# A change to a kernel

A Trainium2 kernel in raw Bass for eight cores. Each change is traced through the code before it is run; then its result is given, and at the end why.

## The inputs

From the reference program:

~~~python
kernel_name = 'mk_prb_d1_jaxref_1024_69aaa1'
~~~

The reference program's inputs, by name, type and shape, before any split over the cores:

~~~text
L0_attn_inputs: float32 [8, 8192, 1024]
L0_attn_ln1_g: float32 [1024]
L0_attn_ln1_b: float32 [1024]
L0_attn_ln2_g: float32 [1024]
L0_attn_ln2_b: float32 [1024]
L0_attn_tm_mix_k: float32 [1024]
L0_attn_tm_mix_v: float32 [1024]
L0_attn_tm_mix_r: float32 [1024]
L0_attn_tm_Wk: float32 [1024, 1024]
L0_attn_tm_Wv: float32 [1024, 1024]
L0_attn_tm_Wr: float32 [1024, 1024]
L0_attn_time_decay: float32 [1024]
L0_attn_time_first: float32 [1024]
L0_attn_Wo: float32 [1024, 1024]
L0_attn_cm_mix_k: float32 [1024]
L0_attn_cm_mix_r: float32 [1024]
L0_attn_cm_Wk: float32 [1024, 4096]
L0_attn_cm_Wv: float32 [4096, 1024]
L0_attn_cm_Wr: float32 [1024, 1024]
L0_ffn_W1: float32 [4096, 1024]
L0_ffn_b1: float32 [4096]
L0_ffn_W2: float32 [1024, 4096]
L0_ffn_b2: float32 [1024]
~~~

## The kernel

This version passes the check below. Parts that the changes do not touch are left out, as marked.

~~~python
# ... lines 1 to 4 stand in the diff
import concourse.bass as bass
import concourse.mybir as mybir
from concourse.bass_utils import run_bass_kernel_spmd
F32 = mybir.dt.float32
BF16 = mybir.dt.bfloat16
I8 = mybir.dt.int8
AF = mybir.ActivationFunctionType
ALU = mybir.AluOpType
AX = mybir.AxisListType.X
E = 1024
FF = 4096
EC = E // 128
FC = FF // 128
NT = 512
T_TOTAL = 8192
N_CORES = 8
LN0_EPS = 1e-5
LN_EPS = 1e-3
ENGS = ("tensor", "vector", "scalar", "sync", "gpsimd")
LAG = 4
# ... lines 25 to 30 stand in the diff
    def __init__(self):
        self.ops = {k: [] for k in ENGS}
        self.count = defaultdict(int)
        self.seen = {k: defaultdict(int) for k in ENGS}
    def put(self, eng, fn, waits=(), sem="own", by=1):
        ws = []
        for tok in waits:
# ... lines 38 to 43 left out
        if sem == "own":
            sem = self.OWN.get(eng)
        if sem is not None:
            self.count[sem] += by
        self.ops[eng].append((ws, fn, sem, by))
        return (sem, self.count[sem]) if sem is not None else None
class Lanes:
    def __init__(self):
        self.pos = 0.0
        self.budget = 0.0
        self.lanes = []
        self.paced = None
    def start(self, prio, gen):
        lane = [prio, gen, 0.0]
        self.lanes.append(lane)
        self.lanes.sort(key=lambda x: x[0])
        return lane
# ... lines 61 to 80 left out
    def drain(self, lane, until=lambda: False):
        while lane in self.lanes and not until():
            ahead = next((x for x in self.lanes if x is not lane and x[0] < lane[0]), None)
            got = self.step(ahead if ahead is not None else lane)
            if got is not None and got > 0:
                self.budget -= got
        self.budget = max(self.budget, -3000.0)
    def pace(self, gen, every):
        self.paced = [gen, every, self.pos]
    def pace_out(self):
        if self.paced is not None:
            for _ in self.paced[0]:
                pass
            self.paced = None
# ... lines 95 to 102 left out
def build_program(t_total=T_TOTAL):
    n_tiles = t_total // NT
    nc = bass.Bass("TRN2", target_bir_lowering=False, dynamic_dma_scratch_size=4096)
    xS = nc.dram_tensor("xS", [n_tiles, 128, EC * NT], F32, kind="ExternalInput").ap()
# ... lines 107 to 109 left out
    ROWS = {"wkvr": 8, "wo": 4, "cwr": 8, "cwk": 16, "cwv": 16, "w1t": 16, "w2t": 16}
    COLS = {"wkvr": 3072, "wo": 2048, "cwr": 1024, "cwk": 2048, "cwv": 2048,
            "w1t": 2048, "w2t": 2048}
    wdram, zdram = {}, {}
    for w in ROWS:
        wdram[w] = nc.dram_tensor(w, [ROWS[w] * 128, COLS[w]], F32, kind="ExternalInput").ap()
        zdram[w] = nc.dram_tensor("z" + w, [ROWS[w] * 128, COLS[w]], BF16, kind="Internal").ap()
# ... lines 117 to 129 stand in the diff
    ones_f = S("ones_f", [128, 128])
    cst = {e: S(f"cst{i}", [128, 1]) for i, e in
           enumerate((LN0_EPS, LN_EPS, LN0_EPS * LN_EPS, 1.0))}
    for val, t in cst.items():
# ... lines 134 to 140 stand in the diff
    x = S("x", [128, EC * NT])
    xn = [S(f"xn{i}", [128, EC * NT], BF16) for i in range(2)]
    xk = S("xk", [128, EC * NT], BF16)
    xv = S("xv", [128, EC * NT], BF16)
    xr = S("xr", [128, EC * NT], BF16)
    xk2 = S("xk2", [128, EC * NT], BF16)
# ... lines 147 to 165 stand in the diff
    ringA = [S(f"ra{i}", [128, 3072], BF16) for i in range(2)]
    ringB = [S(f"rb{i}", [128, 2048], BF16) for i in range(NB_RING)]
    ringC = [S(f"rc{i}", [128, 1024], BF16) for i in range(2)]
    tin = [ringB[NB_EARLY + i].bitcast(F32) for i in range(3)]
# ... lines 170 to 176 stand in the diff
                + ["XN0", "XN1"] + [f"RL{i}" for i in range(3)] + [f"RS{i}" for i in range(3)]
                + ["XC0", "XC1", "TI0", "TI1", "TI2", "TO0", "TO1"])
    sems = {nm: enter(nc.semaphore("sem_" + nm)) for nm in semnames}
    st = Streams()
    ln = Lanes()
    def DVE(fn, *waits):
        return st.put("vector", fn, waits)
    def ACT(fn, *waits):
        return st.put("scalar", fn, waits)
    def PE(fn, waits=(), inc=True):
        return st.put("tensor", fn, waits, sem="own" if inc else None)
    def dma(eng, sem, out, in_, *waits):
        return st.put(eng, lambda e: e.dma_start(out=out, in_=in_), waits, sem=sem, by=16)
    def ck(t, c):
        return t[:, c * NT:(c + 1) * NT]
    def pair(t, p):
        return t[:, p * 2 * NT:(p + 1) * 2 * NT].rearrange("q (c n) -> q c n", c=2)
    def twice(t):
# ... lines 195 to 211 stand in the diff
            self.name, self.slots, self.n, self.at = name, slots, len(slots), 0
            self.free = [[] for _ in slots]
    rA, rB, rC = Ring("A", ringA), Ring("B", ringB), Ring("C", ringC)
# ... lines 215 to 233 stand in the diff
        ring.at += 1
# ... lines 235 to 240 stand in the diff
        unit[2].free[unit[3]] = [tok]
    def block(bank, slot, col, rhs, start, stop, *waits):
        w = list(waits)
        if start:
            w += bank_free[bank]
        tok = None
        for k in range(8):
            tok = PE(lambda t, k=k: t.matmul(pb[bank][:], slot[:, col + k * 128:col + (k + 1) * 128],
                                             rhs[k], start=start and k == 0, stop=stop and k == 7),
                     w if k == 0 else (), inc=k == 7)
        return tok
    short = {"banks": [2, 3, 4, 5, 6, 7], "at": 0}
    def short_bank():
        bk = short["banks"][short["at"] % len(short["banks"])]
        short["at"] += 1
        return bk
    xn_st = {}
# ... lines 258 to 266 stand in the diff
        t4 = DVE(lambda v: v.tensor_add(TT[:, 0, 0:NT], TT[:, 0, 0:NT], TT[:, 0, NT:2 * NT]), t3)
        yield 750.0
        yield -2500.0
        bk = short_bank()
# ... lines 271 to 283 stand in the diff
        for p in range(4):
            s = ACT(lambda s_, p=p: s_.activation(out=sq[:].rearrange("q a n -> q (a n)")[:, p * 1024:(p + 1) * 1024],
                                                  in_=x[:, p * 1024:(p + 1) * 1024], func=AF.Square), d[p], t5)
        yield -4500.0
        bk2 = short_bank()
        sqv = sq[:].rearrange("q a n -> q (a n)")
        for c in range(EC):
            t6 = PE(lambda t, c=c: t.matmul(pb[bk2][:], ones_bf[:], ck(sqv, c), start=c == 0, stop=c == EC - 1),
                    [s, *bank_free[bk2]] if c == 0 else (), inc=c == EC - 1)
# ... lines 293 to 299 stand in the diff
        ACT(lambda s_: s_.activation(out=R0[:], in_=R0[:], func=AF.Exp, scale=-0.5), a1)
        tk[f"rstd{j}"] = ACT(lambda s_: s_.activation(out=R01[:], in_=R01[:], func=AF.Exp, scale=-0.5), a2)
# ... lines 302 to 308 stand in the diff
        a0 = ACT(lambda s: s.copy(out=h[:, :, 0:1], in_=last[:, 2 * p:2 * p + 2].unsqueeze(2)),
                 hp_free[i], tk["init"], tk["const"])
        for c in range(2):
            a1 = ACT(lambda s, c=c: s.activation(out=h[:, c, 1:NT + 1], in_=src[:, c, :], func=AF.Identity,
                                                 scale=cv[gname][:, 2 * p + c:2 * p + c + 1],
                                                 bias=cv[bname][:, 2 * p + c:2 * p + c + 1]), src_tok)
        a2 = ACT(lambda s: s.copy(out=last[:, 2 * p:2 * p + 2].unsqueeze(2), in_=h[:, :, NT:NT + 1]), a0, a1)
        return h, i, a2
    def mix(h, i, ready, p, outs, first):
        tc = TT[:, 2, :].rearrange("q (c n) -> q c n", c=2)
        t = DVE(lambda v: v.tensor_sub(tc, h[:, :, 1:NT + 1], h[:, :, 0:NT]), ready,
                tk.get("mixed"))
        yield 1300.0
        for mname, dst in outs:
            for c in range(2):
                m = DVE(lambda v, c=c, mname=mname, dst=dst: v.scalar_tensor_tensor(
                    out=ck(dst, 2 * p + c), in0=tc[:, c, :], scalar=cv[mname][:, 2 * p + c:2 * p + c + 1],
                    in1=h[:, c, 0:NT], op0=ALU.mult, op1=ALU.add), t, *first)
# ... lines 327 to 369 stand in the diff
        free2 = [tk.get("cwk_done"), tk.get("cwr_done"), tk.get("w1_done")]
# ... lines 371 to 383 stand in the diff
            elif p == 0:
                yield -2000.0
# ... lines 386 to 441 stand in the diff
        toks = []
        prev = wkv_lanes[-1] if wkv_lanes else None
        if prev is not None:
            ln.drain(prev, lambda: wk.get("banks") == wk["begun"])
        for i, (bk, src) in enumerate(((5, xk), (6, xv), (7, xr))):
            toks.append(block(bk, unit[0], i * 1024, [ck(src, k) for k in range(8)], True, True,
                              unit[1], tk[f"mix{t}"]))
            ln.advance(BLOCK_NS)
        release(unit, toks[-1])
        tk["kvr_done"] = toks[-1]
        def run():
            for cost in wkv(t, g, 5, 6, 7, *toks):
                yield cost
        if prev is not None and prev in ln.lanes:
            ln.drain(prev)
        wk["begun"] = (t, g)
        wkv_lanes.append(ln.start(1, run()))
    ro_free = [None] * 3
# ... lines 460 to 468 left out
        row, half = n // 2, n % 2
        tok = dma("gpsimd", f"TI{i}", tin[i][:], wdram[w][row * 128:(row + 1) * 128, half * 1024:(half + 1) * 1024],
                  ti_free[i])
        return i, tok
    def tern_blocks(w):
        ahead = [tern_load(w, 0), tern_load(w, 1)]
        for n in range(32):
            if n + 2 < 32:
                ahead.append(tern_load(w, n + 2))
            yield n, ahead.pop(0)
    def tern_sum(w, base):
        for n, (i, tok) in tern_blocks(w):
            o = n % 2
            xc_free[o] = ti_free[i] = tk["acc"] = ACT(
                lambda s, i=i, o=o, n=n: s.activation(out=tout[o][:], in_=tin[i][:], func=AF.Abs,
# ... lines 484 to 504 stand in the diff
            row, half = n // 2, n % 2
# ... lines 506 to 512 stand in the diff
    res_tok = {}
    def w1_stage(f):
        short["banks"], short["at"] = [2, 3, 4, 5, 6, 7], 0
        unit = None
        for m in range(FC):
            if m % 2 == 0:
                unit = fetch("w1t", m // 2)
            bk = short_bank()
            tok = block(bk, unit[0], (m % 2) * 1024, [ck(xk2, k) for k in range(8)], True, True,
                        unit[1], tk[f"xnf{f}"])
            if m % 2:
                release(unit, tok)
            gel[m] = ACT(lambda s, m=m, bk=bk: s.activation(out=ck(big, m), in_=pb[bk][:], func=AF.Gelu,
                                                            bias=cv["b1f"][:, m:m + 1]), tok, *big_free[m // 8])
            bank_free[bk] = [gel[m]]
            ln.advance(BLOCK_NS)
        tk["w1_done"] = tok
# ... lines 530 to 539 left out
        unit = None
# ... lines 541 to 564 left out
    def wo_stage(t):
        short["banks"], short["at"] = [2, 3, 4, 5, 6, 7], 0
        cur = xn[t % 2]
        unit = None
        ev = None
        for c in range(EC):
            if c % 2 == 0:
                unit = fetch("wo", c // 2)
            bk = short_bank()
            tok = block(bk, unit[0], (c % 2) * 1024, [ck(att, k) for k in range(8)], True, True, unit[1], tk["att"])
            if c % 2:
                release(unit, tok)
            ev = DVE(lambda v, c=c, bk=bk: v.tensor_add(ck(cur, c), ck(cur, c), pb[bk][:]), tok, xn_st[t])
            bank_free[bk] = [ev]
# ... lines 579 to 602 stand in the diff
    def cwk_block(m, unit):
        bk = short_bank()
        tok = block(bk, unit[0], (m % 2) * 1024, [ck(xk2, k) for k in range(8)], True, True, unit[1], tk["mix2"])
        if m % 2:
            release(unit, tok)
        i = m % 2
        a1 = ACT(lambda s, i=i, bk=bk: s.activation(out=RC[i][:], in_=pb[bk][:], func=AF.Relu), tok, rl_free[i])
        bank_free[bk] = [a1]
        sqr[m] = ACT(lambda s, i=i, m=m: s.activation(out=ck(big, m), in_=RC[i][:], func=AF.Square), a1,
                     *big_free[m // 8])
# ... lines 613 to 631 stand in the diff
                    unit[1], sqr[8 * q + 7])
        if q % 2:
            release(unit, tok)
        if c == EC - 1:
            big_free[q] = [tok]
# ... lines 637 to 736 stand in the diff
            load_xnf(f + 1)
        w2_stage(f)
    st.put("gpsimd", lambda g: g.engine_nop(),
           [(f"RS{r}", st.count[f"RS{r}"]) for r in range(3)], sem=None)
    with nc.Block() as blk:
        def realize(name):
            def body(eng):
                for ws, fn, sem, by in st.ops[name]:
# ... lines 745 to 747 left out
                    if sem is not None:
# ... lines 749 to 766 left out
def _vec_layout(v):
    n = v.shape[0] // 128
    return np.ascontiguousarray(v.reshape(n, 128).T)
def _x_stream(x2d, t_total=T_TOTAL):
    n_tiles = t_total // NT
# ... lines 772 to 774 left out
    n_tiles = t_total // NT
# ... lines 776 to 778 left out
def _prep_weights(inp):
    f32 = lambda a: np.asarray(a, dtype=np.float32)
    kvr = [_blocks(f32(inp[k]), 8, 8) for k in ("L0_attn_tm_Wk", "L0_attn_tm_Wv", "L0_attn_tm_Wr")]
    return {
# ... lines 783 to 786 left out
        "w1t": _pairs(_blocks(f32(inp["L0_ffn_W1"]).T, 8, 32)),
        "cwv": _halves(_blocks(f32(inp["L0_attn_cm_Wv"]), 32, 8)),
        "w2t": _halves(_blocks(f32(inp["L0_ffn_W2"]).T, 32, 8)),
    }
def _prep_vecs(inp):
    names = {"g1": "L0_attn_ln1_g", "b1v": "L0_attn_ln1_b", "g2": "L0_attn_ln2_g", "b2v": "L0_attn_ln2_b",
# ... lines 793 to 799 stand in the diff
    L0_attn_tm_Wv, L0_attn_tm_Wr, L0_attn_time_decay, L0_attn_time_first,
    L0_attn_Wo, L0_attn_cm_mix_k, L0_attn_cm_mix_r, L0_attn_cm_Wk,
    L0_attn_cm_Wv, L0_attn_cm_Wr, L0_ffn_W1, L0_ffn_b1, L0_ffn_W2, L0_ffn_b2,
):
    x = np.asarray(L0_attn_inputs, dtype=np.float32)
    B, T, E_ = x.shape
    assert (T, E_) == (T_TOTAL, E) and B == N_CORES
    inp = dict(
        L0_attn_tm_Wk=L0_attn_tm_Wk, L0_attn_tm_Wv=L0_attn_tm_Wv,
        L0_attn_tm_Wr=L0_attn_tm_Wr, L0_attn_Wo=L0_attn_Wo,
        L0_attn_cm_Wr=L0_attn_cm_Wr, L0_attn_cm_Wk=L0_attn_cm_Wk,
        L0_attn_cm_Wv=L0_attn_cm_Wv, L0_ffn_W1=L0_ffn_W1, L0_ffn_W2=L0_ffn_W2,
        L0_attn_ln1_g=L0_attn_ln1_g, L0_attn_ln1_b=L0_attn_ln1_b,
# ... lines 813 to 820 left out
    vecs = _prep_vecs(inp)
# ... lines 822 to 833 left out
~~~

## The check

Each version is built for the chip and then run in the instruction-level simulator with its race detector on. The run must end, and the outputs must be finite and agree with the reference within bounds. A version can fail by a data race, a semaphore race, a deadlock, NaN or inf, wrong values, a read of memory that it has not written, or a refusal by the build. The simulator fills memory that was never written with NaN and refuses most reads of bytes that still belong to an earlier tile.

## Change 1, to the kernel above

~~~diff
--- before.py
+++ after.py
@@ -1,4 +1,3 @@
-import itertools
 import numpy as np
 from collections import defaultdict
 from contextlib import ExitStack
@@ -25,6 +24,8 @@
 NB_RING = 7
 NB_EARLY = 4
 BLOCK_NS = 1740.0
+SUM_NS = 3700.0
+WRITE_NS = 6000.0
 N_CASTS = 8 + 2 + 8 + 8
 class Streams:
     OWN = {"tensor": "T", "vector": "V", "scalar": "S"}
@@ -117,13 +118,17 @@
     VEC = {"g1": EC, "b1v": EC, "g2": EC, "b2v": EC, "mk": EC, "mv": EC,
            "mr": EC, "cmk": EC, "cmr": EC, "td": EC, "tf": EC, "b2f": EC,
            "b1f": FC}
-    vdram = {v: nc.dram_tensor(v, [128, n], F32, kind="ExternalInput").ap()
-             for v, n in VEC.items()}
+    n_vec = sum(VEC.values())
+    vdram = nc.dram_tensor("vecs", [128, n_vec], F32, kind="ExternalInput").ap()
     ctx = ExitStack()
     enter = ctx.enter_context
     def S(name, shape, dt=F32):
         return enter(nc.sbuf_tensor(name, shape, dt))
-    cv = {v: S("c_" + v, [128, n]) for v, n in VEC.items()}
+    vecs = S("vecs_s", [128, n_vec])
+    cv, at = {}, 0
+    for v, n in VEC.items():
+        cv[v] = vecs[:, at:at + n]
+        at += n
     wdec = S("wdec", [128, EC])
     cuw = S("cuw", [128, EC])
     ones_bf = S("ones_bf", [128, 128], BF16)
@@ -134,7 +139,7 @@
         nc.const_aps.register(F32, val, t[:])
     hlast = S("hlast", [128, EC], BF16)
     h2last = S("h2last", [128, EC], BF16)
-    carry = S("carry", [128, EC, 3])
+    carry = S("carry", [128, EC, 5])
     acc = S("acc", [128, 64])
     tsum = S("tsum", [128, 2])
     inv = S("inv", [128, 2])
@@ -147,19 +152,18 @@
     xr2 = S("xr2", [128, EC * NT], BF16)
     att = S("att", [128, EC * NT], BF16)
     big = S("big", [128, FC * NT], BF16)
-    W3 = S("W3", [128, 3, NT + 1])
-    E3 = S("E3", [128, 3, NT])
-    AB = S("AB", [128, 2, NT])
+    W4 = S("W4", [128, 4, NT + 1])
+    SS = S("SS", [128, 2, NT])
+    ND = S("ND", [128, 2, NT])
     ER = S("ER", [128, NT])
+    GG = S("GG", [128, EC // 2 * NT], BF16)
     TT = S("TT", [128, 3, 2 * NT])
     sq = TT.bitcast(BF16)
     hp = [S(f"hp{i}", [128, 2, NT + 1], BF16) for i in range(2)]
-    M0 = S("M0", [128, NT])
+    MM = S("MM", [128, NT])
     R0 = S("R0", [128, NT])
     R01 = S("R01", [128, NT])
-    M2 = S("M2", [128, NT])
     R2 = S("R2", [128, NT])
-    VT = S("VT", [128, NT])
     RC = [S(f"RC{i}", [128, NT]) for i in range(2)]
     RO = [S(f"RO{i}", [128, NT]) for i in range(3)]
     XC = [S(f"XC{i}", [128, NT]) for i in range(2)]
@@ -170,7 +174,7 @@
     tq = [ringB[NB_EARLY + i].bitcast(I8) for i in range(3)]
     tout = [t.bitcast(BF16) for t in XC]
     pb = [enter(nc.psum_tensor(f"pb{i}", [128, NT], F32)) for i in range(8)]
-    semnames = (["T", "V", "S", "CONST", "X", "XNF"]
+    semnames = (["T", "V", "S", "CONST", "X", "XP0", "XP1", "XP2", "XP3", "XNF"]
                 + [f"A{i}" for i in range(2)] + [f"B{i}" for i in range(NB_RING)]
                 + [f"C{i}" for i in range(2)]
                 + [f"Z{n}" for n in range(N_CASTS)]
@@ -195,17 +199,16 @@
         return t[:].unsqueeze(1).broadcast_to([128, 2, NT])
     tk = {}
     bank_free = [[] for _ in range(8)]
-    for v in VEC:
-        dma("sync", "CONST", cv[v][:], vdram[v])
-    tk["const"] = ("CONST", st.count["CONST"])
-    tk["x0"] = dma("gpsimd", "X", x[:], xS[0])
+    tk["const"] = dma("scalar", "CONST", vecs[:], vdram)
+    x_in = {0: [dma("sync", f"XP{p}", x[:, p * 1024:(p + 1) * 1024], xS[0][:, p * 1024:(p + 1) * 1024])
+                for p in range(4)]}
     for t, val in [(ones_bf, 1.0), (ones_f, 1.0), (hlast, 0.0), (h2last, 0.0), (carry, 0.0)] + \
             [(t, v) for v, t in cst.items()]:
         z = DVE(lambda v, t=t, val=val: v.memset(t[:], val))
     tk["init"] = DVE(lambda v: v.memset(carry[:, :, 0:1], -1.0e38), z)
-    a = ACT(lambda s: s.activation(out=wdec[:], in_=cv["td"][:], func=AF.Exp), tk["const"], tk["init"])
+    a = ACT(lambda s: s.activation(out=wdec[:], in_=cv["td"], func=AF.Exp), tk["const"], tk["init"])
     tk["wd0"] = DVE(lambda v: v.tensor_scalar_mul(out=wdec[:], in0=wdec[:], scalar1=-1.0), a)
-    a = DVE(lambda v: v.tensor_add(cuw[:], wdec[:], cv["tf"][:]), tk["wd0"], tk["const"])
+    a = DVE(lambda v: v.tensor_add(cuw[:], wdec[:], cv["tf"]), tk["wd0"], tk["const"])
     tk["cuw"] = ACT(lambda s: s.activation(out=cuw[:], in_=cuw[:], func=AF.Exp), a)
     class Ring:
         def __init__(self, name, slots):
@@ -215,19 +218,17 @@
     rB.n = NB_EARLY
     RING = {"wkvr": rA, "cwr": rC}
     zready = {}
-    def cast(n, parts):
+    def cast(n, *after):
+        parts = CASTS[n]
         for w, lo, hi in parts:
             rows = slice(lo * 128, hi * 128)
-            tok = dma("gpsimd", f"Z{n}", zdram[w][rows, :], wdram[w][rows, :])
+            tok = dma("gpsimd", f"Z{n}", zdram[w][rows, :], wdram[w][rows, :], *after)
         for w, lo, hi in parts:
             for row in range(lo, hi):
                 zready[(w, row)] = [tok]
     CASTS = ([[("wkvr", i, i + 1)] for i in range(8)] + [[("wo", 2 * i, 2 * i + 2)] for i in range(2)]
              + [[("cwk", 2 * i, 2 * i + 2)] for i in range(8)]
              + [[("cwr", i, i + 1), ("cwv", 2 * i, 2 * i + 2)] for i in range(8)])
-    def casts(lo, hi):
-        for n in range(lo, hi):
-            cast(n, CASTS[n])
     def fetch(w, row):
         ring = RING.get(w, rB)
         i = ring.at % ring.n
@@ -235,6 +236,7 @@
         slot = ring.slots[i]
         rows = slice(row * 128, (row + 1) * 128)
         sem = f"{ring.name}{i}"
+        assert len(zready[(w, row)]) == (2 if w in ("w1t", "w2t") else 1)
         ready = dma("sync", sem, slot[:], zdram[w][rows, :], *ring.free[i], *zready[(w, row)])
         return slot, ready, ring, i
     def release(unit, tok):
@@ -258,9 +260,10 @@
     big_free = [[] for _ in range(4)]
     def ln0_stats(j):
         a0, b0 = TT[:, 0, :], TT[:, 1, :]
-        t1 = DVE(lambda v: v.tensor_add(a0, x[:, 0:1024], x[:, 1024:2048]), tk[f"x{j}"], tk.get("sq_free"))
+        t1 = DVE(lambda v: v.tensor_add(a0, x[:, 0:1024], x[:, 1024:2048]), *x_in[j][:2],
+                 tk.get("sq_free"))
         yield 1220.0
-        t2 = DVE(lambda v: v.tensor_add(b0, x[:, 2048:3072], x[:, 3072:4096]))
+        t2 = DVE(lambda v: v.tensor_add(b0, x[:, 2048:3072], x[:, 3072:4096]), *x_in[j][2:])
         yield 1220.0
         t3 = DVE(lambda v: v.tensor_add(a0, a0, b0), t1, t2)
         yield 1300.0
@@ -271,13 +274,13 @@
         t5 = PE(lambda t: t.matmul(pb[bk][:], ones_f[:], TT[:, 0, 0:NT], start=True, stop=True),
                 [t4, *bank_free[bk]])
         ln.pos += 900.0
-        m0 = ACT(lambda s: s.activation(out=M0[:], in_=pb[bk][:], func=AF.Copy, scale=1.0 / E),
-                 t5, tk.get("d_done"))
+        m0 = ACT(lambda s: s.activation(out=MM[:], in_=pb[bk][:], func=AF.Copy, scale=1.0 / E),
+                 t5, tk.get("d_done"), tk.get("ln2_done"))
         bank_free[bk] = [m0]
         yield -2500.0
         d = []
         for p in range(4):
-            d.append(DVE(lambda v, p=p: v.tensor_sub(pair(x, p), pair(x, p), twice(M0)), m0))
+            d.append(DVE(lambda v, p=p: v.tensor_sub(pair(x, p), pair(x, p), twice(MM)), m0))
             yield 1220.0
         tk["d_done"] = d[-1]
         s = None
@@ -293,7 +296,7 @@
         ln.pos += BLOCK_NS
         tk["sq_free"] = t6
         a1 = ACT(lambda s_: s_.activation(out=R0[:], in_=pb[bk2][:], func=AF.Ln, scale=1.0 / E, bias=LN0_EPS),
-                 t6, tk.get("ln0_done"))
+                 t6, tk.get("ln0_done"), tk.get("norm_done"))
         a2 = ACT(lambda s_: s_.activation(out=R01[:], in_=pb[bk2][:], func=AF.Ln, scale=(1.0 + LN_EPS) / E,
                                           bias=LN0_EPS * LN_EPS))
         bank_free[bk2] = [a2]
@@ -302,7 +305,7 @@
     hp_free = [None, None]
     tt_free = [None, None]
     hp_at = {"n": 0}
-    def shift_mix(src_tok, p, gname, bname, last, first, outs, src):
+    def shift_mix(src_tok, p, gname, bname, last, src):
         i = hp_at["n"] % 2
         hp_at["n"] += 1
         h = hp[i]
@@ -327,43 +330,61 @@
                 yield 760.0
         hp_free[i] = m
         tk["mixed"] = m
-    def ln0_apply(j):
-        cur = xn[j % 2]
+    mixer = {"hold": False, "busy": False}
+    def ln0_mix(j):
         pend = None
         kvr_free = [tk.get("kvr_done")]
-        for p in range(5):
-            if p < 4:
-                tn = DVE(lambda v, p=p: v.tensor_mul(pair(cur, p), pair(x, p), twice(R0)),
-                         tk[f"rstd{j}"], tk.get(f"x2_free{j % 2}"))
-                yield 1220.0
-                ta = TT[:, p % 2, :].rearrange("q (c n) -> q c n", c=2)
-                ts = DVE(lambda v, p=p, ta=ta: v.tensor_mul(ta, pair(x, p), twice(R01)),
-                         tt_free[p % 2], tk.get("sq_free"))
-                yield 1220.0
-                nxt = (*shift_mix(ts, p, "g1", "b1v", hlast, None, None, ta), p)
-                tt_free[p % 2] = nxt[2]
+        outs = [("mk", xk), ("mv", xv), ("mr", xr)]
+        for p in range(4):
+            if mixer["hold"]:
+                if pend is not None:
+                    yield from mix(*pend, outs, kvr_free)
+                    pend = None
+                mixer["busy"] = False
+                while mixer["hold"]:
+                    yield -2000.0
+            mixer["busy"] = True
+            ta = TT[:, p % 2, :].rearrange("q (c n) -> q c n", c=2)
+            ts = DVE(lambda v, p=p, ta=ta: v.tensor_mul(ta, pair(x, p), twice(R01)),
+                     tk[f"rstd{j}"], tt_free[p % 2], tk.get("sq_free"))
+            nxt = (*shift_mix(ts, p, "g1", "b1v", hlast, ta), p)
+            tt_free[p % 2] = nxt[2]
+            yield 1220.0
             if pend is not None:
-                for cost in mix(*pend, [("mk", xk), ("mv", xv), ("mr", xr)], kvr_free):
-                    yield cost
-            elif p == 0:
+                yield from mix(*pend, outs, kvr_free)
+            else:
                 yield -2500.0
             pend = nxt
+        yield from mix(*pend, outs, kvr_free)
+        mixer["busy"] = False
         tk["ln0_done"] = ts
         tk[f"mix{j}"] = tk["mixed"]
+    def ln0_norm(j):
+        cur = xn[j % 2]
+        for p in range(4):
+            tn = DVE(lambda v, p=p: v.tensor_mul(pair(cur, p), pair(x, p), twice(R0)),
+                     tk[f"rstd{j}"], tk.get(f"x2_free{j % 2}"))
+            yield 1220.0
+        tk["norm_done"] = tn
         xn_st[j] = dma("gpsimd", f"XN{j % 2}", xnS[j], cur[:], tn)
-        if j + 1 < n_tiles:
-            tk[f"x{j + 1}"] = dma("gpsimd", "X", x[:], xS[j + 1], ts)
+    def load_x(j):
+        if j < n_tiles:
+            x_in[j] = [dma("gpsimd", "X", x[:], xS[j], tk["ln0_done"], tk["norm_done"])] * 4
+    def ln0_apply(j):
+        yield from ln0_mix(j)
+        yield from ln0_norm(j)
+        load_x(j + 1)
     def ln2_apply(t, s1, s2, bk1, bk2):
         cur = xn[t % 2]
-        a1 = ACT(lambda s: s.activation(out=M2[:], in_=pb[bk1][:], func=AF.Copy, scale=1.0 / E), s1,
-                 tk.get("ln2_done"))
-        a2 = ACT(lambda s: s.activation(out=VT[:], in_=pb[bk1][:], func=AF.Square, scale=1.0 / E))
+        a1 = ACT(lambda s: s.activation(out=MM[:], in_=pb[bk1][:], func=AF.Copy, scale=1.0 / E), s1,
+                 tk.get("ln2_done"), tk.get("d_done"))
+        a2 = ACT(lambda s: s.activation(out=R2[:], in_=pb[bk1][:], func=AF.Square, scale=1.0 / E))
         bank_free[bk1] = [a2]
         yield -900.0
-        v1 = DVE(lambda v: v.scalar_tensor_tensor(out=VT[:], in0=pb[bk2][:], scalar=1.0 / E, in1=VT[:],
+        v1 = DVE(lambda v: v.scalar_tensor_tensor(out=R2[:], in0=pb[bk2][:], scalar=1.0 / E, in1=R2[:],
                                                   op0=ALU.mult, op1=ALU.subtract), a2, s2)
         bank_free[bk2] = [v1]
-        a3 = ACT(lambda s: s.activation(out=R2[:], in_=VT[:], func=AF.Ln, bias=LN_EPS), v1)
+        a3 = ACT(lambda s: s.activation(out=R2[:], in_=R2[:], func=AF.Ln, bias=LN_EPS), v1)
         a4 = ACT(lambda s: s.activation(out=R2[:], in_=R2[:], func=AF.Exp, scale=-0.5), a3)
         yield 760.0
         pend = None
@@ -371,13 +392,13 @@
         for p in range(5):
             if p < 4:
                 ta = TT[:, p % 2, :].rearrange("q (c n) -> q c n", c=2)
-                t1 = DVE(lambda v, p=p, ta=ta: v.tensor_sub(ta, pair(cur, p), twice(M2)), a1,
-                         tt_free[p % 2], s2)
+                t1 = DVE(lambda v, p=p, ta=ta: v.tensor_sub(ta, pair(cur, p), twice(MM)), a1,
+                         tt_free[p % 2], s2, tk.get("sq_free"))
                 yield 1220.0
                 t2 = DVE(lambda v, ta=ta: v.tensor_mul(ta, ta, twice(R2)), t1, a4)
+                nxt = (*shift_mix(t2, p, "g2", "b2v", h2last, ta), p)
+                tt_free[p % 2] = nxt[2]
                 yield 1300.0
-                nxt = (*shift_mix(t2, p, "g2", "b2v", h2last, None, None, ta), p)
-                tt_free[p % 2] = nxt[2]
             if pend is not None:
                 for cost in mix(*pend, [("cmk", xk2), ("cmr", xr2)], free2):
                     yield cost
@@ -386,56 +407,62 @@
             pend = nxt
         tk["ln2_done"] = t2
         tk["mix2"] = tk["mixed"]
+        mixer["hold"] = False
     wk = {}
     def wkv(t, g, kb, vb, rb, ktok, vtok, rtok):
+        now, old = slice(1, NT + 1), slice(0, NT)
         w_b = wdec[:, g:g + 1].broadcast_to([128, NT])
         er = ACT(lambda s: s.activation(out=ER[:], in_=pb[rb][:], func=AF.Exp, scale=-1.0), rtok, wk.get("er_free"))
         bank_free[rb] = [er]
-        c0 = ACT(lambda s: s.copy(out=W3[:, :, 0:1], in_=carry[:, g, :].unsqueeze(2)),
-                 wk.get("w3_free"), tk["init"])
-        p = DVE(lambda v: v.tensor_tensor_scan(out=W3[:, 0, 1:NT + 1], data0=w_b, data1=pb[kb][:],
+        c0 = ACT(lambda s: s.copy(out=W4[:, 0:3, 0:1], in_=carry[:, g, 0:3].unsqueeze(2)),
+                 wk.get("w4_free"), tk["init"])
+        p = DVE(lambda v: v.tensor_tensor_scan(out=W4[:, 0, now], data0=w_b, data1=pb[kb][:],
                                                initial=carry[:, g, 0:1], op0=ALU.add, op1=ALU.max),
-                ktok, wk.get("carry_out"), tk["wd0"])
+                ktok, wk.get("carry_out"), tk["wd0"], wk.get("w4_free"))
         yield 1290.0
-        d0 = DVE(lambda v: v.scalar_tensor_tensor(out=E3[:, 2, :], in0=W3[:, 0, 0:NT],
-                                                  scalar=wdec[:, g:g + 1], in1=W3[:, 0, 1:NT + 1],
-                                                  op0=ALU.add, op1=ALU.subtract), p, c0, wk.get("e3_free"))
+        d0 = DVE(lambda v: v.scalar_tensor_tensor(out=W4[:, 3, now], in0=W4[:, 0, old],
+                                                  scalar=wdec[:, g:g + 1], in1=W4[:, 0, now],
+                                                  op0=ALU.add, op1=ALU.subtract), p, c0)
         yield 800.0
-        d1 = DVE(lambda v: v.tensor_sub(E3[:, 1, :], pb[kb][:], W3[:, 0, 1:NT + 1]), p)
+        d1 = DVE(lambda v: v.tensor_sub(W4[:, 2, now], pb[kb][:], W4[:, 0, now]), p)
         bank_free[kb] = [d1]
         yield 700.0
-        ex = ACT(lambda s: s.activation(out=E3[:, 1:3, :], in_=E3[:, 1:3, :], func=AF.Exp), d0, d1)
+        ex = ACT(lambda s: s.activation(out=W4[:, 2:4, now], in_=W4[:, 2:4, now], func=AF.Exp), d0, d1)
+        if wk.get("last") is not None:
+            wk["last"]()
+            yield 700.0
         yield -1500.0
-        bv = DVE(lambda v: v.tensor_mul(E3[:, 0, :], E3[:, 1, :], pb[vb][:]), ex, vtok)
+        bv = DVE(lambda v: v.tensor_mul(W4[:, 1, now], W4[:, 2, now], pb[vb][:]), ex, vtok)
         bank_free[vb] = [bv]
         wk["banks"] = (t, g)
         yield 700.0
-        s2 = DVE(lambda v: v.tensor_tensor_scan(out=W3[:, 2, 1:NT + 1], data0=E3[:, 2, :], data1=E3[:, 1, :],
-                                                initial=carry[:, g, 2:3], op0=ALU.mult, op1=ALU.add), ex)
+        s2 = DVE(lambda v: v.tensor_tensor_scan(out=SS[:, 1, :], data0=W4[:, 2, old], data1=W4[:, 3, now],
+                                                initial=carry[:, g, 4:5], op0=ALU.add, op1=ALU.mult), ex, c0)
         yield 1290.0
-        s1 = DVE(lambda v: v.tensor_tensor_scan(out=W3[:, 1, 1:NT + 1], data0=E3[:, 2, :], data1=E3[:, 0, :],
-                                                initial=carry[:, g, 1:2], op0=ALU.mult, op1=ALU.add), bv)
+        s1 = DVE(lambda v: v.tensor_tensor_scan(out=SS[:, 0, :], data0=W4[:, 1, old], data1=W4[:, 3, now],
+                                                initial=carry[:, g, 3:4], op0=ALU.add, op1=ALU.mult), bv)
         yield 1350.0
-        wk["carry_out"] = ACT(lambda s: s.copy(out=carry[:, g, :].unsqueeze(2), in_=W3[:, :, NT:NT + 1]), s1, s2)
-        ab = DVE(lambda v: v.tensor_mul(AB[:], E3[:, 2, :].unsqueeze(1).broadcast_to([128, 2, NT]),
-                                        W3[:, 1:3, 0:NT]), s1, s2, c0, wk.get("ab_free"))
-        wk["w3_free"] = ab
-        yield 1300.0
-        nd = DVE(lambda v: v.scalar_tensor_tensor(out=AB[:], in0=E3[:, 0:2, :], scalar=cuw[:, g:g + 1],
-                                                  in1=AB[:], op0=ALU.mult, op1=ALU.add), ab, tk["cuw"])
-        wk["e3_free"] = nd
+        ACT(lambda s: s.copy(out=carry[:, g, 0:3].unsqueeze(2), in_=W4[:, 0:3, NT:NT + 1]), s1)
+        wk["carry_out"] = ACT(lambda s: s.copy(out=carry[:, g, 3:5].unsqueeze(2), in_=SS[:, :, NT - 1:NT]), s1)
+        nd = DVE(lambda v: v.scalar_tensor_tensor(out=ND[:], in0=W4[:, 1:3, now], scalar=cuw[:, g:g + 1],
+                                                  in1=SS[:], op0=ALU.mult, op1=ALU.add), s1, tk["cuw"], wk.get("nd_free"))
+        wk["w4_free"] = nd
         yield 1350.0
-        de = DVE(lambda v: v.scalar_tensor_tensor(out=AB[:, 1, :], in0=ER[:], scalar=1.0, in1=AB[:, 1, :],
+        de = DVE(lambda v: v.scalar_tensor_tensor(out=ND[:, 1, :], in0=ER[:], scalar=1.0, in1=ND[:, 1, :],
                                                   op0=ALU.add, op1=ALU.mult), nd, er)
         wk["er_free"] = de
         yield 800.0
-        l1 = ACT(lambda s: s.activation(out=AB[:, 1, :], in_=AB[:, 1, :], func=AF.Ln), de)
-        l2 = ACT(lambda s: s.activation(out=AB[:, 1, :], in_=AB[:, 1, :], func=AF.Exp, scale=-1.0), l1)
-        yield -2500.0
-        at = DVE(lambda v: v.tensor_mul(ck(att, g), AB[:, 0, :], AB[:, 1, :]), l2, tk.get("wo_done"))
-        wk["ab_free"] = at
-        tk["att"] = at
-        yield 700.0
+        l1 = ACT(lambda s: s.activation(out=ND[:, 1, :], in_=ND[:, 1, :], func=AF.Ln), de)
+        l2 = ACT(lambda s: s.activation(out=ND[:, 1, :], in_=ND[:, 1, :], func=AF.Exp, scale=-1.0), l1)
+        def last():
+            wk["nd_free"] = tk["att"] = DVE(lambda v: v.tensor_mul(ck(att, g), ND[:, 0, :], ND[:, 1, :]), l2,
+                                            tk.get("wo_done"))
+            wk["last"] = None
+        wk["last"] = last
+        if g == EC - 1:
+            yield -2500.0
+            last()
+            yield 700.0
     wkv_lanes = []
     def kvr_group(t, g):
         unit = fetch("wkvr", g)
@@ -484,21 +511,24 @@
                                                       accum_out=acc[:, base + n:base + n + 1]),
                 tok, xc_free[o])
             yield 1
-    def tern_scale(col):
-        r = DVE(lambda v: v.tensor_reduce(out=tsum[:, col:col + 1], in_=acc[:, 32 * col:32 * col + 32], axis=AX,
-                                          op=ALU.add), tk["acc"])
+    def tern_scale():
+        for col in range(2):
+            r = DVE(lambda v, col=col: v.tensor_reduce(out=tsum[:, col:col + 1], in_=acc[:, 32 * col:32 * col + 32],
+                                                       axis=AX, op=ALU.add), tk["acc"])
+        yield 1
         bk = short_bank()
-        m = PE(lambda t: t.matmul(pb[bk][:, 0:1], ones_f[:], tsum[:, col:col + 1], start=True, stop=True),
+        m = PE(lambda t: t.matmul(pb[bk][:, 0:2], ones_f[:], tsum[:], start=True, stop=True),
                [r, *bank_free[bk]])
-        a = DVE(lambda v: v.tensor_scalar(out=inv[:, col:col + 1], in0=pb[bk][:, 0:1],
-                                          scalar1=1.0 / (E * FF), scalar2=1e-8, op0=ALU.mult, op1=ALU.max), m)
+        a = DVE(lambda v: v.tensor_scalar(out=inv[:], in0=pb[bk][:, 0:2], scalar1=1.0 / (E * FF), scalar2=1e-8,
+                                          op0=ALU.mult, op1=ALU.max), m)
         bank_free[bk] = [a]
-        tk[f"inv{col}"] = DVE(lambda v: v.reciprocal(out=inv[:, col:col + 1], in_=inv[:, col:col + 1]), a)
+        tk["inv"] = DVE(lambda v: v.reciprocal(out=inv[:], in_=inv[:]), a)
+        yield 1
     def tern_write(w, col):
         for n, (i, tok) in tern_blocks(w):
             o = n % 2
             q = ACT(lambda s, i=i: s.activation(out=tq[i][:, 0:1024], in_=tin[i][:], func=AF.Copy,
-                                                scale=inv[:, col:col + 1]), tok, tk[f"inv{col}"])
+                                                scale=inv[:, col:col + 1]), tok, tk["inv"])
             c = DVE(lambda v, i=i, o=o: v.tensor_scalar(out=tout[o][:], in0=tq[i][:, 0:1024], scalar1=1.0, scalar2=-1.0,
                                                         op0=ALU.min, op1=ALU.max), q, to_free[o], xc_free[o])
             ti_free[i] = xc_free[o] = c
@@ -506,7 +536,15 @@
             to_free[o] = dma("gpsimd", f"TO{o}",
                              zdram[w][row * 128:(row + 1) * 128, half * 1024:(half + 1) * 1024], tout[o][:], c)
             zready.setdefault((w, row), []).append(to_free[o])
+            ln.budget -= 700.0
             yield 1
+    def tern_run():
+        yield from tern_sum("w1t", 0)
+        yield from tern_sum("w2t", 32)
+        ln.paced[1] = WRITE_NS
+        yield from tern_scale()
+        yield from tern_write("w1t", 0)
+        yield from tern_write("w2t", 1)
     gel = {}
     def load_xnf(f):
         tk[f"xnf{f}"] = dma("gpsimd", "XNF", xk2[:], xnS[f], xn_st[f], tk.get("cwk_done"), tk.get("w1_done"))
@@ -579,24 +617,26 @@
             if c % 2:
                 p = c // 2
                 s = ACT(lambda s_, p=p: s_.activation(
-                    out=sq[:].rearrange("q a n -> q (a n)")[:, p * 1024:(p + 1) * 1024],
-                    in_=cur[:, p * 1024:(p + 1) * 1024], func=AF.Square), ev, tk.get("sq_free"), tk.get("mixed"))
+                    out=xk2[:, p * 1024:(p + 1) * 1024], in_=cur[:, p * 1024:(p + 1) * 1024], func=AF.Square),
+                    ev, tk.get("w1_done"), tk.get("cwk_done"))
             ln.advance(BLOCK_NS, 750.0)
         tk["wo_done"] = tok
         return ev, s
+    mix_lanes = []
     def ln2_stats(t, ev, s):
         cur = xn[t % 2]
         bk1, bk2 = short_bank(), short_bank()
-        sqv = sq[:].rearrange("q a n -> q (a n)")
         for c in range(EC):
             s1 = PE(lambda t_, c=c: t_.matmul(pb[bk1][:], ones_bf[:], ck(cur, c), start=c == 0, stop=c == EC - 1),
                     [ev, *bank_free[bk1]] if c == 0 else (), inc=c == EC - 1)
         ln.advance(BLOCK_NS)
         for c in range(EC):
-            s2 = PE(lambda t_, c=c: t_.matmul(pb[bk2][:], ones_bf[:], ck(sqv, c), start=c == 0, stop=c == EC - 1),
+            s2 = PE(lambda t_, c=c: t_.matmul(pb[bk2][:], ones_bf[:], ck(xk2, c), start=c == 0, stop=c == EC - 1),
                     [s, *bank_free[bk2]] if c == 0 else (), inc=c == EC - 1)
         ln.advance(BLOCK_NS)
-        tk["sq_free"] = s2
+        mixer["hold"] = True
+        for lane in mix_lanes:
+            ln.drain(lane, lambda: not mixer["busy"])
         return ln.start(0, ln2_apply(t, s1, s2, bk1, bk2))
     sqr = {}
     rl_free = [None, None]
@@ -613,19 +653,23 @@
         rl_free[i] = sqr[m]
         tk["cwk_done"] = tok
         ln.advance(BLOCK_NS)
-    def cwr_block(c):
+    gate_free = [None]
+    def cwr_block(c, keep=False):
         unit = fetch("cwr", c)
         bk = short_bank()
         tok = block(bk, unit[0], 0, [ck(xr2, k) for k in range(8)], True, True, unit[1], tk["mix2"])
         release(unit, tok)
         i = c % 2
+        out = ck(GG, c - EC // 2) if keep else RC[i][:]
         a1 = ACT(lambda s, i=i, bk=bk: s.activation(out=RC[i][:], in_=pb[bk][:], func=AF.Exp, scale=-1.0), tok, rl_free[i])
         bank_free[bk] = [a1]
         a2 = ACT(lambda s, i=i: s.activation(out=RC[i][:], in_=RC[i][:], func=AF.Ln, bias=1.0), a1)
-        a3 = ACT(lambda s, i=i: s.activation(out=RC[i][:], in_=RC[i][:], func=AF.Exp, scale=-1.0), a2)
+        a3 = ACT(lambda s, i=i: s.activation(out=out, in_=RC[i][:], func=AF.Exp, scale=-1.0), a2, gate_free[0])
+        if keep:
+            rl_free[i] = a3
         tk["cwr_done"] = tok
         ln.advance(BLOCK_NS)
-        return i, a3
+        return (None if keep else i), out, a3
     def cwv_block(t, c, q, unit, rc):
         bk = c % 2
         tok = block(bk, unit[0], (q % 2) * 1024, [ck(big, 8 * q + k) for k in range(8)], q == 0, q == 3,
@@ -637,100 +681,123 @@
         if q < 3:
             ln.advance(BLOCK_NS)
             return
-        i, a3 = rc
+        i, gate, a3 = rc
         r = ro_at["n"] % 3
         ro_at["n"] += 1
-        e1 = DVE(lambda v, r=r, i=i: v.tensor_mul(RO[r][:], pb[bk][:], RC[i][:]), tok, a3, ro_free[r])
+        e1 = DVE(lambda v, r=r: v.tensor_mul(RO[r][:], pb[bk][:], gate), tok, a3, ro_free[r])
         bank_free[bk] = [e1]
-        rl_free[i] = e1
+        if i is None:
+            gate_free[0] = e1
+        else:
+            rl_free[i] = e1
         e2 = DVE(lambda v, r=r: v.tensor_add(RO[r][:], RO[r][:], ck(xn[t % 2], c)), e1)
         tk[f"x2_free{t % 2}"] = e2
         ro_free[r] = dma("gpsimd", f"RS{r}", resS[t][:, c * NT:(c + 1) * NT], RO[r][:], e2)
         res_tok[(t, c)] = ro_free[r]
         ln.advance(BLOCK_NS, 1500.0)
-    def channel_stage(t, groups, every, first, side):
+    def value_part(t, chunks, gates, between=lambda: None):
+        for c in chunks:
+            between()
+            rc = gates[c] if c in gates else cwr_block(c)
+            for q in range(4):
+                between()
+                if q % 2 == 0:
+                    unit = fetch("cwv", 2 * c + q // 2)
+                cwv_block(t, c, q, unit, rc)
+    def channel_stage(t, chunks, first, every, hooks):
         short["banks"], short["at"] = [2, 3, 4], 0
         n = 0
-        left = list(groups)
-        rc = unit = None
+        left = list(range(EC)) if t + 1 < n_tiles else []
         def between():
             nonlocal n
+            if n in hooks:
+                hooks[n]()
             if left and n >= first and (n - first) % every == 0:
                 kvr_group(t + 1, left.pop(0))
             n += 1
         for m in range(FC):
             between()
-            if m == side[0]:
-                side[1]()
             if m % 2 == 0:
                 unit = fetch("cwk", m // 2)
             cwk_block(m, unit)
         if t + 1 - LAG >= 0:
             load_xnf(t + 1 - LAG)
-        for c in range(EC):
+        gates = {}
+        for c in range(len(chunks), EC):
             between()
-            rc = cwr_block(c)
-            for q in range(4):
-                between()
-                if q % 2 == 0:
-                    unit = fetch("cwv", 2 * c + q // 2)
-                cwv_block(t, c, q, unit, rc)
+            gates[c] = cwr_block(c, keep=True)
+        value_part(t, chunks, gates, between)
         while left:
             kvr_group(t + 1, left.pop(0))
+        return gates
     def finish_lanes():
         for lane in list(ln.lanes):
             ln.drain(lane)
-    casts(0, 10)
+    for n in range(10):
+        cast(n, x_in[0][3])
     ln.drain(ln.start(2, ln0_stats(0)))
-    ln.drain(ln.start(2, ln0_apply(0)))
-    casts(10, N_CASTS)
+    ln.drain(ln.start(2, ln0_mix(0)))
+    lane_n = ln.start(2, ln0_norm(0))
+    lane_s = None
     for g in range(EC):
         kvr_group(0, g)
-    if n_tiles > 1:
-        ln.start(3, ln0_stats(1))
+        if g == 0:
+            ln.drain(lane_n)
+            load_x(1)
+        cast(10 + g, tk["kvr_done"])
+        if g == 4:
+            lane_s = ln.start(3, ln0_stats(1))
+    for n in range(18, 22):
+        cast(n, tk["kvr_done"])
+    for t in range(LAG):
+        ln.drain(wkv_lanes[-1])
+        ln.drain(lane_s)
+        if t == 1:
+            ln.pace(tern_run(), SUM_NS)
+        lane_m = ln.start(2, ln0_mix(t + 1))
+        mix_lanes[:] = [lane_m]
+        ev, s = wo_stage(t)
+        lane2 = ln2_stats(t, ev, s)
+        if t:
+            value_part(t - 1, range(EC // 2, EC), gates)
+        ln.drain(lane2)
+        lane_n = ln.start(2, ln0_norm(t + 1))
+        first, every = (16, 5) if t == 0 else (11, 5) if t < LAG - 1 else (11, 7)
+        def mixed(lane=lane_m):
+            ln.drain(lane)
+        def normed(t=t, lane=lane_n):
+            ln.drain(lane)
+            load_x(t + 2)
+        def stats(t=t):
+            nonlocal lane_s
+            lane_s = ln.start(3, ln0_stats(t + 2))
+        hooks = {first: mixed, first + 4: normed, first + 16: stats}
+        if t == 0:
+            for i in range(4):
+                hooks[5 + 6 * i] = lambda i=i: cast(22 + i, tk["cwk_done"])
+        gates = channel_stage(t, range(EC if t == LAG - 1 else EC // 2), first, every, hooks)
     finish_lanes()
-    for t in range(n_tiles):
+    for t in range(LAG, n_tiles):
         f = t - LAG
-        more = t + 1 < n_tiles
+        apply0 = ln.start(2, ln0_apply(t + 1)) if t + 1 < n_tiles else None
+        w1_stage(f)
+        ev, s = wo_stage(t)
+        if apply0 is not None:
+            ln.drain(apply0)
+        lane2 = ln2_stats(t, ev, s)
         if f == 0:
+            ln.pace_out()
             rB.n = NB_RING
             xc_free[:] = to_free
             for i in range(3):
                 rB.free[NB_EARLY + i] = [ti_free[i]]
-        apply0 = None
-        if f >= 0:
-            if more:
-                apply0 = ln.start(2, ln0_apply(t + 1))
-            w1_stage(f)
-        if t == 1:
-            ln.pace(itertools.chain(tern_sum("w1t", 0), tern_sum("w2t", 32)), 2700.0)
-        ev, s = wo_stage(t)
-        if apply0 is not None:
-            ln.drain(apply0)
-        lane2 = ln2_stats(t, ev, s)
-        if f >= 0:
-            w2_stage(f)
+        w2_stage(f)
         ln.drain(lane2)
-        if t == 2:
-            tern_scale(0)
-            tern_scale(1)
-            ln.pace(tern_write("w1t", 0), 5000.0)
-        if t == 3:
-            ln.pace(tern_write("w2t", 1), 5000.0)
-        groups = list(range(EC)) if more else []
-        first, every, at = 0, 9, 24
-        if f < 0:
-            if more:
-                apply0 = ln.start(2, ln0_apply(t + 1))
-            first, every, at = 32, 4, 31
-        def next_norm(lane=apply0 if f < 0 else None):
-            if lane is not None:
-                ln.drain(lane)
+        def stats_next(t=t):
             if t + 2 < n_tiles:
                 ln.start(3, ln0_stats(t + 2))
-        channel_stage(t, groups, every, first, (at, next_norm))
+        channel_stage(t, range(EC), 0, 9, {24: stats_next})
         finish_lanes()
-        ln.pace_out()
     for f in range(max(n_tiles - LAG, 0), n_tiles):
         w1_stage(f)
         if f + 1 < n_tiles:
@@ -793,7 +860,7 @@
              "mk": "L0_attn_tm_mix_k", "mv": "L0_attn_tm_mix_v", "mr": "L0_attn_tm_mix_r",
              "cmk": "L0_attn_cm_mix_k", "cmr": "L0_attn_cm_mix_r", "td": "L0_attn_time_decay",
              "tf": "L0_attn_time_first", "b2f": "L0_ffn_b2", "b1f": "L0_ffn_b1"}
-    return {k: _vec_layout(np.asarray(inp[v], dtype=np.float32)) for k, v in names.items()}
+    return {"vecs": np.concatenate([_vec_layout(np.asarray(inp[v], dtype=np.float32)) for v in names.values()], axis=1)}
 def kernel(
     L0_attn_inputs, L0_attn_ln1_g, L0_attn_ln1_b, L0_attn_ln2_g, L0_attn_ln2_b,
     L0_attn_tm_mix_k, L0_attn_tm_mix_v, L0_attn_tm_mix_r, L0_attn_tm_Wk,
~~~

### Trace

1. The diff in order.
- `itertools` goes; pacing constants are added.
- Thirteen vectors become one `vecs` tensor, loaded once on scalar.
- `carry` widens to 5. `W3/E3/AB` become `W4/SS/ND`, and `GG` is new. `M0/M2` become `MM`, and `VT` folds into `R2`.
- The first x load splits over XP0..XP3; `cast` takes waits; `fetch` asserts.
- `ln0_apply` splits into `ln0_mix`, `ln0_norm` and `load_x`, with a `mixer` hold.
- The wkv scans change form and `last` is deferred.
- `tern_scale` handles both columns; `tern_run` chains the phases.
- ln2 squares move from `sq` to `xk2`.
- cwr gates 4..7 may be kept in `GG`, and half of the value part moves into the next tile.
- The main loop is split at LAG.

2. Space, in bytes per partition. Removed: W3 6156, E3 6144, AB 4096, M2 2048, VT 2048 = 20492. Added: W4 8208, SS 4096, ND 4096, GG 4096 = 20496. `carry` grows by 64. Large tensors total about 221208 and small ones about 1824, so 223032. The Trainium skill gives 224 KiB = 229376 active; less the 4096 of scratch, 225280 remains. It fits.

3. Vectors. VEC runs g1, b1v, g2, b2v, mk, mv, mr, cmk, cmr, td, tf, b2f, b1f, and the printed part of `names` has the same order from "g1" on. Columns are 12*8+32 = 128 on both sides. ACT waits CONST at `wdec` and DVE at `cuw`, before any mix. The offsets agree.

4. First x load. `t1` waits XP0 and XP1 (columns 0..2047), `t2` waits XP2 and XP3. Each semaphore has one DMA. Later loads use X, one at a time, behind `ln0_done` and `norm_done`, so no wait can be met by a foreign increment.

5. wkv values. The old scan gave S_i = D_i*S_(i-1)+e_i and then used D_i*S_(i-1). The new one is (data0 + state)*data1 with data0 = `W4[:, 2, old]`: SS_i = (e_(i-1)+SS_(i-1))*D_i, the same quantity. Column 0 comes from `c0`, holding carry 0..2 = -1e38, 0, 0; initials are carry 3 and 4, both 0. At tile end columns NT of rows 0..2 and SS column NT-1 are saved. The order add-then-max in `p` shows the operator order. Values match.

6. wkv ordering. Could `p` overwrite `W4` before the ACT carry copy reads it? It waits `carry_out`, the later of two ACT copies, and the ScalarE queue is strict FIFO by the Trainium skill. `d0` waits `c0`; `s2` waits `ex` and `c0`; `s1` waits `bv`. Could `nd` of group g overwrite `ND` before `last` of g-1 reads it? `wk["last"]()` is traced between `ex` and `bv`, before `nd` reads `nd_free`. Group 7 calls its own `last`, so `tk["att"]` is complete at `wo_stage`, after `ln.drain(wkv_lanes[-1])`. Closed.

7. `MM` is shared by `ln0_stats` and `ln2_apply`. Could their traces interleave? `lane_s` is drained before `wo_stage`, `lane2` before `channel_stage`, and stats start inside the latter. Writers wait `d_done` and `ln2_done`. `R2` as variance: `a2` follows `a1` on ACT, which waited `ln2_done`; `v1`, `a3`, `a4` chain.

8. Hold. `ln2_stats` sets hold and drains `lane_m` until not busy; at its next p it traces `mix(*pend)`, clears busy and yields. Thus neither `hp` nor TT slices have a pending reader when `ln2_apply` uses them. Hold clears at the end of `ln2_apply`, before the `mixed` hook drains `lane_m`. No endless drain. `mixed` runs at n == first, before `kvr_group(t+1, 0)` needs `mix{t+1}`.

9. Squares in `xk2`. ACT waits `w1_done` and `cwk_done`, the last readers. `load_xnf(0)` at t=3 lands before `w1_stage(0)`, which precedes `wo_stage(4)`. The mix that rewrites `xk2` follows `v1`, which waited `s2`. For TT, `sq_free` was added to `t1` of `ln2_apply`, whose wait on `s2` already covers it.

10. Deferred value part. At t=1 chunks 4..7 of tile 0 use `xn[0]`, `big` and `GG`. `lane_n` for tile 2, the next writer of `xn[0]`, starts after it and reads `x2_free0`. `cwk_block` of tile 1 comes later and sees `big_free` from c=7. `GG` is rewritten after `gate_free[0]`, e1 of c=7, the last on an in-order queue. `xr2` was consumed by all eight gates before `ln2_apply(1)`. At t=3 `range(EC)` leaves nothing deferred.

11. Banks. Value chunks use 0 and 1; channel short banks are 2..4; kvr uses 5..7. Does `ln0_stats(1)`, started at g=4 with banks 2..7, take bank 5 amid kvr? Stats 0 took 2 and 3, so stats 1 takes 4, then 5. Reaching 5 needs about 9400 ns of DVE budget. Each kvr group adds about 4855 while wkv costs about 9000, with priority, and drains floor the budget at -3000. Lines 61 to 80 are left out, but under these costs the lane waits until wkv 7 is drained, and `bank_free[5]` is then current.

12. Casts. Hooks at n=5, 11, 17, 23 trace casts 22..25; keys 16, 20, 32 do not collide. Gate fetches of cwr 4..7 begin at n=32. Rows cwv 0..7 come from casts 18..21. The assert of length 1 holds.

13. Ternary pace. From t=1 to t=4 the PE blocks number about 3*106+16 = 334, or 581 µs. Sums take 64*3.7 = 237, scale 12, w1t writes 192: 441 µs, before `w1_stage(0)`. `pace_out` finishes w2t before `w2_stage`. So the assert of length 2 holds. `tsum` columns are both written before the [128, 2] matmul, and `inv` is waited by the writes.

14. Deadlock. Every wait names a token traced earlier, and each queue runs in trace order; the gpsimd casts waiting on `kvr_done` and `cwk_done` depend only on casts traced before them. No cycle.

15. No fault is found. The riskiest access is the stats matmul on bank 5 during the first kvr groups, closed by the lane priority and `ln.drain(wkv_lanes[-1])` before `ln.drain(lane_s)`; next is the `xn` rewrite, closed by `x2_free`. The forecast is a pass, with the unseen scheduler lines as the remaining doubt.

Verdict before the run: it passes the check (chance of passing: 86 in 100).

### Result

The version passed the check. It also gave the right result on a Trainium2 chip.

## Why change 1 passed

A near version failed with a data race:

~~~text
RaceCondition: Single-core race (core 0)
WRITE(xr2) without proper synchronization with prior op READ(xr2) which is PE instruction #1068, but this WRITE is only synchronized with PE instructions through #1027.
Prior Instruction I-1264 :  PE Matmult out=[dt.float32@pb2_set:[[512, 128], [1, 512]]] in=[dt.bfloat16@xr2_set:[[4096, 128], [1, 512]], dt.bfloat16@rc0_set:[[1024, 128], [1, 128]]] start_tensor_calc=True stop_tensor_calc=False tile_size=(128, 128) tile_position=(0, 0) 
[cut]
~~~

From that version to this one (the hunks that bear on the fault; 3 others are left out):

~~~diff
--- before.py
+++ after.py
@@ -157,13 +157,12 @@
     ND = S("ND", [128, 2, NT])
     ER = S("ER", [128, NT])
+    GG = S("GG", [128, EC // 2 * NT], BF16)
     TT = S("TT", [128, 3, 2 * NT])
     sq = TT.bitcast(BF16)
     hp = [S(f"hp{i}", [128, 2, NT + 1], BF16) for i in range(2)]
-    M0 = S("M0", [128, NT])
+    MM = S("MM", [128, NT])
     R0 = S("R0", [128, NT])
     R01 = S("R01", [128, NT])
-    M2 = S("M2", [128, NT])
     R2 = S("R2", [128, NT])
-    VT = S("VT", [128, NT])
     RC = [S(f"RC{i}", [128, NT]) for i in range(2)]
     RO = [S(f"RO{i}", [128, NT]) for i in range(3)]
@@ -655,5 +654,6 @@
         tk["cwk_done"] = tok
         ln.advance(BLOCK_NS)
-    def cwr_block(c):
+    gate_free = [None]
+    def cwr_block(c, keep=False):
         unit = fetch("cwr", c)
         bk = short_bank()
@@ -661,11 +661,14 @@
         release(unit, tok)
         i = c % 2
+        out = ck(GG, c - EC // 2) if keep else RC[i][:]
         a1 = ACT(lambda s, i=i, bk=bk: s.activation(out=RC[i][:], in_=pb[bk][:], func=AF.Exp, scale=-1.0), tok, rl_free[i])
         bank_free[bk] = [a1]
         a2 = ACT(lambda s, i=i: s.activation(out=RC[i][:], in_=RC[i][:], func=AF.Ln, bias=1.0), a1)
-        a3 = ACT(lambda s, i=i: s.activation(out=RC[i][:], in_=RC[i][:], func=AF.Exp, scale=-1.0), a2)
+        a3 = ACT(lambda s, i=i: s.activation(out=out, in_=RC[i][:], func=AF.Exp, scale=-1.0), a2, gate_free[0])
+        if keep:
+            rl_free[i] = a3
         tk["cwr_done"] = tok
         ln.advance(BLOCK_NS)
-        return i, a3
+        return (None if keep else i), out, a3
     def cwv_block(t, c, q, unit, rc):
         bk = c % 2
@@ -679,10 +682,13 @@
             ln.advance(BLOCK_NS)
             return
-        i, a3 = rc
+        i, gate, a3 = rc
         r = ro_at["n"] % 3
         ro_at["n"] += 1
-        e1 = DVE(lambda v, r=r, i=i: v.tensor_mul(RO[r][:], pb[bk][:], RC[i][:]), tok, a3, ro_free[r])
+        e1 = DVE(lambda v, r=r: v.tensor_mul(RO[r][:], pb[bk][:], gate), tok, a3, ro_free[r])
         bank_free[bk] = [e1]
-        rl_free[i] = e1
+        if i is None:
+            gate_free[0] = e1
+        else:
+            rl_free[i] = e1
         e2 = DVE(lambda v, r=r: v.tensor_add(RO[r][:], RO[r][:], ck(xn[t % 2], c)), e1)
         tk[f"x2_free{t % 2}"] = e2
@@ -690,8 +696,8 @@
         res_tok[(t, c)] = ro_free[r]
         ln.advance(BLOCK_NS, 1500.0)
-    def value_part(t, chunks, between=lambda: None):
+    def value_part(t, chunks, gates, between=lambda: None):
         for c in chunks:
             between()
-            rc = cwr_block(c)
+            rc = gates[c] if c in gates else cwr_block(c)
             for q in range(4):
                 between()
@@ -717,7 +723,12 @@
         if t + 1 - LAG >= 0:
             load_xnf(t + 1 - LAG)
-        value_part(t, chunks, between)
+        gates = {}
+        for c in range(len(chunks), EC):
+            between()
+            gates[c] = cwr_block(c, keep=True)
+        value_part(t, chunks, gates, between)
         while left:
             kvr_group(t + 1, left.pop(0))
+        return gates
     def finish_lanes():
         for lane in list(ln.lanes):
@@ -749,5 +760,5 @@
         lane2 = ln2_stats(t, ev, s)
         if t:
-            value_part(t - 1, range(EC // 2, EC))
+            value_part(t - 1, range(EC // 2, EC), gates)
         ln.drain(lane2)
         lane_n = ln.start(2, ln0_norm(t + 1))
@@ -765,5 +776,5 @@
             for i in range(4):
                 hooks[5 + 6 * i] = lambda i=i: cast(22 + i, tk["cwk_done"])
-        channel_stage(t, range(EC if t == LAG - 1 else EC // 2), first, every, hooks)
+        gates = channel_stage(t, range(EC if t == LAG - 1 else EC // 2), first, every, hooks)
     finish_lanes()
     for t in range(LAG, n_tiles):
~~~

The easiest place to break is `xr2`. Its next writer is the mix inside `ln2_apply`, which waits on `free2 = [tk.get("cwk_done"), tk.get("cwr_done"), tk.get("w1_done")]`, and these tokens are captured when the lane reaches that line. `ln2_stats` starts the lane before the deferred `value_part(t - 1, ...)`.

In the near version that deferred part still called `cwr_block(c)`, which reads `xr2`. A block traced after the capture is not in `free2`. The message shows this: PE #1068 reads `xr2` with `rc0` into `pb2`, while the write is ordered only through #1027. Counting banks from `wo_stage`, the deferred chunks 4 to 7 take banks 6, 7, 2, 3, so the read is likely the first matmul of chunk 6. The message does not name the chunk.

Here `gates[c] = cwr_block(c, keep=True)` runs chunks 4 to 7 inside `channel_stage`, and the deferred part takes `gates[c] if c in gates`. All eight `xr2` readers precede the next `ln2_apply`, so the captured `cwr_done` covers them. `GG` holds four gates until their multiply. Its rewrite waits `gate_free[0]`, the `e1` of chunk 7, which also covers chunks 4 to 6 because VectorE is strict FIFO by the Trainium skill. The deciding rule, that a write must be ordered after every earlier reader, comes from the message and the code.

The trace in hindsight. Step 10 decided it: "xr2 was consumed by all eight gates before ln2_apply(1)", together with the `GG` and `gate_free` chain.

Step 7 is false in "stats start inside the latter": `ln0_stats(0)` and `ln0_stats(1)` start before the tile loop. Its conclusion stands, since both are drained before the first `wo_stage`.

Step 15 ranks bank 5 as the riskiest access, where the near version's run points to `xr2`.

Steps 11 and 13 rest on the left-out scheduler lines. The pass settles both doubts for this schedule: no race on bank 5, and the assert in `fetch` fired for neither ternary weight. The recounts hold: 223032 bytes against 225280, 334 blocks, 441 µs.

To carry over. When part of a stage is deferred past the start of the next tile's lane, list each buffer the deferred part still reads, and check that the next writer's wait list is captured after the last of those reads is traced.
